# Macaron block: expert-routed softmax attention before and after linear attention

A Trainium2 kernel in raw Bass, and a series of changes to it. Each change is traced through the code, then its result is given.

The kernel passes every sequence through an expert-routed softmax attention of 16 heads, a linear attention step, and the routed attention again; `order` lists these routed passes as p. The loop over n takes one head per trip, so 16 trips make one phase: TensorE computes scores, transposes and products, ScalarE the exponentials and copies, VectorE the maxima and normalisation, GpSimd the block masks and stack copies, and SP the DMAs. Beside the heads, generators wrapped in `Background` are stepped at a pace set by their recorded size: in phase p the prologue of p + 1 (gates, top-2 choice, values), the epilogue of p - 1 (output projection), and the linear attention and layer norm of other passes. All of them are finished before the next phase starts. `put` appends each instruction to its engine's queue with semaphore waits, and the tables `free` and `made` carry the (semaphore, count) pairs by which a buffer is released or declared ready.

## The inputs

The reference program's inputs, by name, type and shape:

~~~text
L0_attn_x: float32 [32, 256, 128]
L0_attn_Wq: float32 [128, 128]
L0_attn_bq: float32 [128]
L0_attn_Wk: float32 [2, 128, 128]
L0_attn_bk: float32 [2, 128]
L0_attn_Wv: float32 [2, 128, 128]
L0_attn_bv: float32 [2, 128]
L0_attn_Wo: float32 [128, 128]
L0_attn_bo: float32 [128]
L0_attn_ln_g: float32 [128]
L0_attn_ln_b: float32 [128]
L0_ffn_Wq: float32 [16, 64, 128]
L0_ffn_Wk: float32 [16, 64, 128]
L0_ffn_Wv: float32 [8, 64, 128]
L0_ffn_Ws: float32 [16, 8, 128]
L0_ffn_Wd: float32 [16, 8, 128]
L0_ffn_Wo: float32 [8, 128, 64]
~~~

## The kernel

This version passes the check below.

~~~python
from contextlib import ExitStack
import concourse.bass as bass
from concourse import mybir
F32 = mybir.dt.float32
F32R = mybir.dt.float32r
ALU = mybir.AluOpType
ACT = mybir.ActivationFunctionType
AX_X = mybir.AxisListType.X
P = 128
TK = 16
EPS = 1e-5
MISC = 3
XRING = 8
LOWEST = -3.0e38
def macaron_kernel(nc, x, WqT, WkT, WvT, WgT, WoT, aWq, aWkv, aWo, b_q, b_kv, b_o, ln_g, ln_b,
                   ident_d, order_d, delta_d, ramp_d, heads_d, out):
    NSEQ, T, C = x.shape
    NT = T // P
    E, DH = WoT.shape[1], WoT.shape[0]
    H = WqT.shape[1] // DH
    HP = H // 2
    NG = T // TK
    NP = 2 * NG
    G2 = 2 * E
    HR = P // G2
    R = H // HR
    QG = 4
    NC = NG // QG
    CH = 2
    NCH = HP // CH
    QRING = 3
    QSCALE = float(DH) ** -0.5
    SSCALE = (1.0 / 512.0) ** 2
    assert C == P and 2 * DH == P and TK * HP == P and TK * E == P and T == 2 * P and H == 16
    ctx = ExitStack()
    with ctx:
        def sb(name, shape, dtype=F32):
            return ctx.enter_context(nc.sbuf_tensor(name, shape, dtype))
        def pb(name, shape):
            return ctx.enter_context(nc.psum_tensor(name, shape, F32))
        ident = sb("ident", [P, P])
        keyorder = sb("keyorder", [P, P])
        delta = sb("delta", [P, TK * E])
        ramp = sb("ramp", [P, E])
        headmask = sb("headmask", [P, P])
        wq = sb("wq", [P, H * DH])
        wk = sb("wk", [P, H * DH])
        wv = sb("wv", [P, E * DH])
        wg = sb("wg", [P, H * G2])
        wo = sb("wo", [P, E, C])
        awq = sb("awq", [P, C])
        awkv = sb("awkv", [P, 4 * C])
        awo = sb("awo", [P, C])
        bq = sb("bq", [P, 1])
        bkv = sb("bkv", [P, 4 * C])
        bo = sb("bo", [P, C])
        lng = sb("lng", [P, 1])
        lnb = sb("lnb", [P, 1])
        X = sb("X", [P, XRING, NT, C])
        XN = sb("XN", [P, 2, NT, C])
        XNT = sb("XNT", [P, 3, T])
        XKT = sb("XKT", [P, 2, T])
        STAT = sb("STAT", [P, 3, NT, 6])
        MV = sb("MV", [P, 3, NT, 2])
        RSTD = sb("RSTD", [P, 3, NT])
        power = sb("power", [P, NT])
        HI = sb("HI", [P, 4, CH, T], F32R)
        LO = sb("LO", [P, 2, CH, T], F32R)
        QS = sb("QS", [P, QRING, CH, 2, T], F32R)
        KS = sb("KS", [P, QRING, CH, 2, T], F32R)
        KL = sb("KL", [P, QRING, CH, T], F32R)
        GE = sb("GE", [2 * G2, T, HP])
        GS = sb("GS", [P, NP, 2, E])
        F1 = sb("F1", [P, NP, 2, E])
        FW = sb("FW", [P, NP, 2, E])
        GM = sb("GM", [P, NP, 2, E])
        MAXV = sb("MAXV", [P, NP * 2])
        MAXR = sb("MAXR", [P, NP * 2])
        SG = sb("SG", [P, NP, E])
        MIX = sb("MIX", [P, 2, NG, E])
        MASK = sb("MASK", [P, 3, NP, E])
        PJ = sb("PJ", [DH, T, E])
        PR = sb("PR", [P, NG, DH])
        BLK = sb("BLK", [P, 2, QG * 2, TK * E])
        MT = sb("MT", [P, 2, NC, QG * HP])
        BT = sb("BT", [P, 2, 2, QG, P])
        VT = sb("VT", [P, T, HP])
        V = sb("V", [P, 2, NT, HP, P])
        PB = sb("PB", [P, 4, NT, T])
        PT = sb("PT", [P, 4, NT, T])
        NMAX = sb("NMAX", [P, 4, NT])
        SUM = sb("SUM", [P, 4, NT])
        RSUM = sb("RSUM", [P, 4, NT])
        AT = sb("AT", [P, 2, T, HP])
        AN = sb("AN", [P, 2, QG, P])
        OT = sb("OT", [P, E, T])
        KV = sb("KV", [P, NT, 4 * C])
        S0 = sb("S0", [P, C])
        ST = sb("ST", [P, C])
        AQ = sb("AQ", [P, T])
        AO = sb("AO", [P, NT, C])
        AON = sb("AON", [P, NT, C])
        AOT = sb("AOT", [P, T])
        psS = [pb(f"psS{i}", [P, NT, T]) for i in range(2)]
        psT = [pb(f"psT{i}", [P, NT, T]) for i in range(2)]
        psO = pb("psO", [P, T])
        psM = [pb(f"psM{i}", [P, 512]) for i in range(MISC)]
        count, handle = {}, {}
        def sem(name):
            handle[name] = ctx.enter_context(nc.semaphore(name))
            count[name] = 0
            return name
        s_const = sem("s_const")
        s_x = [sem(f"s_x{i}") for i in range(XRING)]
        s_move = [sem(f"s_move{i}") for i in range(4)]
        s_hi = sem("s_hi")
        s_stack = sem("s_stack")
        s_out = sem("s_out")
        s_dve = sem("s_dve")
        s_act = sem("s_act")
        s_pool = sem("s_pool")
        s_blk = sem("s_blk")
        s_score = sem("s_score")
        s_max = sem("s_max")
        s_exp = sem("s_exp")
        s_rsum = sem("s_rsum")
        s_norm = sem("s_norm")
        s_pt = sem("s_pt")
        s_ptc = sem("s_ptc")
        s_pv = sem("s_pv")
        s_oc = sem("s_oc")
        s_fill = [sem(f"s_fill{i}") for i in range(MISC)]
        s_free = [sem(f"s_free{i}") for i in range(MISC)]
        queue = {"pe": [], "dve": [], "act": [], "pool": [], "sp": []}
        waited = {}
        def put(engine, step, waits=(), signal=None, by=1):
            for name, value in waits:
                if value > waited.get((engine, name), 0):
                    waited[engine, name] = value
                    queue[engine].append(("wait", name, value))
            queue[engine].append(("do", step, signal, by))
            if signal is not None:
                count[signal] += by
                return signal, count[signal]
        def play(engine, eng):
            for what in queue[engine]:
                if what[0] == "wait":
                    eng.wait_ge(handle[what[1]], what[2])
                else:
                    ins = what[1](eng)
                    if what[2] is not None:
                        ins.then_inc(handle[what[2]], what[3])
        def copy(engine, dst, src, waits, signal, scale=None):
            if engine == "act":
                return put("act", lambda e: e.activation(dst, src, ACT.Copy, scale=scale or 1.0),
                           waits, signal)
            if scale is None:
                return put("dve", lambda e: e.tensor_copy(dst, src), waits, signal)
            return put("dve", lambda e: e.tensor_scalar(dst, src, scale, None, ALU.mult), waits, signal)
        bank_at = [0]
        bank_free = [[] for _ in range(MISC)]
        def fill(steps, waits):
            b = bank_at[0] % MISC
            bank_at[0] += 1
            todo = steps(psM[b])
            for n, step in enumerate(todo):
                last = n == len(todo) - 1
                full = put("pe", step, list(waits) + bank_free[b] if n == 0 else (),
                           s_fill[b] if last else None)
            return b, full
        def drain(b, full, engine, dst, src, waits=(), scale=None):
            m = copy(engine, dst, src, [full, *waits], s_free[b], scale)
            bank_free[b] = [m]
            return m
        load = [0.0]
        def mm(dst, lhsT, rhs, start=True, stop=True):
            columns = max(64, rhs.free_size()) * (1 if lhsT.free_size() > DH else 0.5)
            load[0] += 4 * columns / 2400
            return lambda e: e.matmul(dst, lhsT, rhs, start=start, stop=stop)
        def tr(dst, src):
            k = src.shape[0]
            load[0] += 2 * P / 2400
            return lambda e: e.transpose(dst, src, ident[0:k, 0:k])
        consts = [(ident, ident_d), (keyorder, order_d), (delta, delta_d), (ramp, ramp_d), (headmask, heads_d), (wq, WqT),
                  (wg, WgT), (wk, WkT), (wv, WvT), (awq, aWq), (awkv, aWkv), (awo, aWo)]
        loaded_x = {}
        stored = {}
        def load_x(s):
            waits = [stored[s - XRING]] if s >= XRING else []
            loaded_x[s] = put("sp", lambda e: e.dma_start(X[:, s % XRING], x[s].rearrange("(n p) c -> p n c", p=P)),
                              waits, s_x[s % XRING], 16)
        load_x(0)
        for dst, src in consts:
            put("sp", lambda e, d=dst, s=src: e.dma_start(d[:], s), (), s_const, 16)
        for half in range(2):
            put("sp", lambda e, h=half: e.dma_start(wo[h * DH:(h + 1) * DH], WoT), (), s_const, 16)
        for dst, src in ((bq, b_q), (lng, ln_g), (lnb, ln_b)):
            put("sp", lambda e, d=dst, s=src: e.dma_start(d[:, :], s.rearrange("(p a) -> p a", a=1)), (), s_const, 16)
        for dst, src in ((bkv, b_kv), (bo, b_o)):
            put("sp", lambda e, d=dst, s=src: e.dma_start(d[:, :], s.partition_broadcast(P)), (), s_const, 16)
        const = (s_const, count[s_const])
        put("dve", lambda e: e.tensor_tensor(awq[:, :], awq[:, :], ident[:, :], ALU.add), [const], s_dve)
        for i in range(4):
            resid = put("dve", lambda e, i=i: e.tensor_tensor(awkv[:, i * C:(i + 1) * C], awkv[:, i * C:(i + 1) * C],
                                                              ident[:, :], ALU.add), [], s_dve)
        powers = put("pool", lambda e: e.memset(power[:, :], -0.5), (), s_pool)
        def layernorm(k, src, dst, ready, dst_free):
            for n in range(NT):
                m = put("dve", lambda e, n=n: e.bn_stats(STAT[:, k, n, :], src(n)), ready, s_dve)
            for n in range(NT):
                m = put("dve", lambda e, n=n: e.bn_aggr(MV[:, k, n, :], STAT[:, k, n, :]), [m], s_dve)
            yield
            m = put("pool", lambda e: e.tensor_scalar(RSTD[:, k, :], MV[:, k, :, 1], EPS, None, ALU.add), [m], s_pool)
            m = put("pool", lambda e: e.tensor_tensor(RSTD[:, k, :], RSTD[:, k, :], power[:, :], ALU.pow), [m, powers], s_pool)
            yield
            for n in range(NT):
                m2 = put("dve", lambda e, n=n: e.tensor_scalar(dst(n), src(n), MV[:, k, n, 0:1], RSTD[:, k, n:n + 1],
                                                               ALU.subtract, ALU.mult), [m, *dst_free], s_dve)
            normed[k] = m2
        normed = {}
        x_ready = {}
        free = {}
        made = {}
        def transpose_tokens(k, src, dst):
            b, full = fill(lambda M: [tr(M[:, n * P:(n + 1) * P], src(n)) for n in range(NT)], [normed[k], const])
            return b, full
        stages = []
        clock = [0.0]
        sizes = {}
        class Background:
            LIGHT = 0.1
            def __init__(self, steps, kind, start, end):
                self.steps, self.kind, self.start, self.end = steps, kind, start, end
                self.size, self.at, self.done = sizes.get(kind, 20.0), 0.0, False
            def step(self):
                before = load[0]
                if next(self.steps, "end") == "end":
                    self.done = True
                    sizes[self.kind] = self.at
                self.at += load[0] - before + self.LIGHT
            def due(self, now):
                goal = self.size * (now - self.start) / (self.end - self.start)
                return not self.done and self.at < goal
            def finish(self):
                while not self.done:
                    self.step()
        def choose(p, m):
            o = p % 2
            gall, f1, fw, gm = ([t[:, :, :, :].rearrange("p a b e -> p (a b) e") for t in (GS, F1, FW, GM)])
            shape = [P, 2 * NP, E]
            def over_e(t):
                return t[:, :].unsqueeze(2).to_broadcast(shape)
            ramps = ramp[:, :].unsqueeze(1).to_broadcast(shape)
            sig = put("act", lambda e: e.activation(SG[:, :, :], GS[:, :, 0, :], ACT.Exp, scale=-1.0),
                      [m, *free.get("SG", [])], s_act)
            yield
            def pick(values, m, chosen):
                m = put("dve", lambda e: e.tensor_reduce(MAXV[:, :], values, AX_X, ALU.max), [m], s_dve)
                yield
                m = put("dve", lambda e: e.tensor_tensor(fw, values, over_e(MAXV), ALU.is_equal), [m], s_dve)
                yield
                m = put("dve", lambda e: e.tensor_tensor(fw, fw, ramps, ALU.mult), [m], s_dve)
                yield
                m = put("dve", lambda e: e.tensor_reduce(MAXR[:, :], fw, AX_X, ALU.max), [m], s_dve)
                yield
                m = put("dve", lambda e: e.tensor_tensor(chosen, fw, over_e(MAXR), ALU.is_equal), [m], s_dve)
                made["pick"] = m
                yield
            yield from pick(gall, m, f1)
            m = put("dve", lambda e: e.scalar_tensor_tensor(gm, f1, LOWEST, gall, ALU.mult, ALU.add),
                    [made["pick"]], s_dve)
            yield from pick(gm, m, gm)
            m = made["pick"]
            put("dve", lambda e: e.tensor_tensor(MASK[:, p % 3, :, :], F1[:, :, 1, :], GM[:, :, 1, :], ALU.add),
                [m, *free.get(("MASK", p % 3), [])], s_dve)
            made["MASK", p] = (s_dve, count[s_dve])
            m = put("dve", lambda e: e.tensor_tensor(F1[:, :, 0, :], F1[:, :, 0, :], GM[:, :, 0, :], ALU.add), [m], s_dve)
            yield
            m2 = put("dve", lambda e: e.tensor_scalar(SG[:, :, :], SG[:, :, :], 1.0, None, ALU.add), [sig], s_dve)
            m2 = put("dve", lambda e: e.reciprocal(SG[:, :, :], SG[:, :, :]), [m2, m], s_dve)
            yield
            m = put("dve", lambda e: e.tensor_tensor(MIX[:, :, :, :].rearrange("p a g e -> p g a e"),
                                                     F1[:, :, 0, :].rearrange("p (g a) e -> p g a e", a=2),
                                                     SG[:, :, :].rearrange("p (g a) e -> p g a e", a=2), ALU.mult),
                    [m2], s_dve)
            free["SG"] = [m]
            free["GS"] = [m]
            yield
            mt = put("dve", lambda e: e.transpose(MT[:, :, :, :].rearrange("p a b c -> p (a b c)"),
                                                  MIX[:, :, :, :].rearrange("p a g e -> p (a g e)")),
                     [m, *free.get("MT", [])], s_dve)
            made["MT", p] = mt
            yield
            made["BT", p] = [value_blocks(c, mt) for c in range(2)]
        def norm(p, s):
            if s not in loaded_x:
                load_x(s)
            ready = x_ready.get(s, [loaded_x[s]])
            yield from layernorm(0, lambda n: X[:, s % XRING, n, :], lambda n: XN[:, 0, n, :], ready, free.get("XN0", []))
        def project(c, k):
            p, i = divmod(c, NCH)
            o, ring = p % 2, c % QRING
            w, xt, stack = ((wq, XNT, QS), (wk, XKT, KS))[k]
            hi, lo = HI[:, 2 * k + c % 2, :, :], (LO[:, c % 2, :, :], KL[:, ring, :, :])[k]
            scale = (QSCALE, 1.0)[k]
            stack_free = free.get(("QK", ring), [])
            b, full = fill(lambda M: [mm(M[:, j * T:(j + 1) * T], w[:, (CH * i + j) * P:(CH * i + j + 1) * P], xt[:, o, :])
                                      for j in range(CH)], made["XT", p])
            free["XNT" if k == 0 else "XKT", o] = [full]
            src = psM[b][:, :].rearrange("p (j t) -> p j t", j=CH)
            hi32 = hi.bitcast(F32)
            m = put("act", lambda e: e.activation(hi, src, ACT.Copy, scale=scale),
                    [full, *free.get(("HI", k, c % 2), [])], s_hi)
            low = put("dve", lambda e: e.scalar_tensor_tensor(lo, src, scale, hi32, ALU.mult, ALU.subtract),
                      [m, *(stack_free if k else free.get(("LO", c % 2), []))], s_free[b])
            bank_free[b] = [low]
            both = stack[:, ring, :, :, :]
            cp = put("pool", lambda e: e.tensor_copy(both, hi32.unsqueeze(2).to_broadcast([P, CH, 2, T])),
                     [m, *stack_free], s_stack)
            for par in range(2):
                own, other = slice(par * DH, par * DH + DH), slice(DH - par * DH, 2 * DH - par * DH)
                moved = (LO[own, c % 2, :, :], hi[own])[k]
                dma = put("sp", lambda e, par=par, other=other, moved=moved:
                          e.dma_start(stack[other, ring, :, par, :].bitcast(F32), moved.bitcast(F32)),
                          [low, cp], s_move[2 * k + c % 2], 16)
            free["HI", k, c % 2] = [low, cp, dma]
            if k == 0:
                free["LO", c % 2] = [dma]
            made["QK"[k], c] = [low, cp, dma]
        def prologue(p, s):
            o = p % 2
            b, full = transpose_tokens(0, lambda n: XN[:, 0, n, :], None)
            free["XN0"] = [full]
            xnt = drain(b, full, "act", XNT[:, o, :], psM[b][:, 0:T], free.get(("XNT", o), []))
            b, full = fill(lambda M: [(lambda e, n=n: e.transpose(M[:, n * P:(n + 1) * P], XN[:, 0, n, :], keyorder[:, :]))
                                      for n in range(NT)], [normed[0], const])
            free["XN0"] = [full]
            xkt = drain(b, full, "dve", XKT[:, o, :], psM[b][:, 0:T], free.get(("XKT", o), []))
            made["XT", p] = [xnt, xkt]
            yield
            b, full = fill(lambda M: [mm(M[:, r * T:(r + 1) * T], wg[:, r * P:(r + 1) * P], XNT[:, o, :])
                                      for r in range(R)], [xnt])
            for q in range(HR // 2):
                ge = drain(b, full, "act", GE[:, :, q::HR // 2].rearrange("p t r -> p r t"),
                           psM[b][q * 2 * G2:(q + 1) * 2 * G2, :].rearrange("p (r t) -> p r t", r=R), free.get("GE", []))
            yield
            pj = []
            for i in range(2):
                b, full = fill(lambda M: [mm(M[:, j * T:(j + 1) * T], wv[:, (2 * i + j) * P:(2 * i + j + 1) * P], XKT[:, o, :])
                                          for j in range(2)], [xkt])
                for half in range(2):
                    src = psM[b][half * DH:(half + 1) * DH, :].rearrange("p (j t) -> p j t", j=2)
                    dst = PJ[:, :, 4 * i + half:4 * i + half + 3:2].rearrange("p t j -> p j t")
                    m = drain(b, full, ("act", "dve")[i], dst, src, free.get("PJ", []))
                pj.append(m)
                yield
            for i in range(2):
                half = NG // 2
                b, full = fill(lambda M: [tr(M[:, g * DH:(g + 1) * DH],
                                             PJ[:, (i * half + g) * TK:(i * half + g + 1) * TK, :].rearrange("d t e -> d (t e)"))
                                          for g in range(half)], pj)
                pr = drain(b, full, "act", PR[:, i * half:(i + 1) * half, :],
                           psM[b][:, :].rearrange("p (g d) -> p g d", d=DH), free.get("PR", []))
                yield
            free["PJ"] = [full]
            b, full = fill(lambda M: [tr(M[:, g * 2 * G2:(g + 1) * 2 * G2], GE[:, g * TK:(g + 1) * TK, :].rearrange("p t h -> p (t h)"))
                                      for g in range(NG)], [ge])
            free["GE"] = [full]
            m = drain(b, full, "act", GS[:, :, :, :].rearrange("p a b e -> p (a b e)"), psM[b][:, :], free.get("GS", []))
            chain = Background(choose(p, m), "choose", clock[0], clock[0] + 5)
            stages.append(chain)
            yield
            chain.finish()
            mt = made["MT", p]
            bt = made["BT", p]
            for c in range(NC):
                b, full = fill(lambda M: [mm(M[par * DH:(par + 1) * DH, k * P:(k + 1) * P], PR[:, c * QG + k, :],
                                             BT[:, c % 2, par, k, :]) for k in range(QG) for par in range(2)], [bt[c], pr])
                free["BT", c % 2] = [full]
                free["PR"] = [full]
                if c + 2 < NC:
                    bt.append(value_blocks(c + 2, mt))
                made["VT", c] = drain(b, full, ("act", "dve")[c % 2], VT[:, c * QG * TK:(c + 1) * QG * TK, :],
                                      psM[b][:, :].rearrange("p (t h) -> p t h", h=HP), free.get("VT", []))
                yield
            free["MT"] = [bt[-1]]
            for i in range(4):
                jt, hp0 = i // 2, 4 * (i % 2)
                b, full = fill(lambda M: [tr(M[:, j * P:(j + 1) * P], VT[:, jt * P:(jt + 1) * P, hp0 + j]) for j in range(4)],
                               [made["VT", a] for a in range(NC)])
                made["V", p, i] = drain(b, full, ("act", "dve")[i % 2], V[:, o, jt, hp0:hp0 + 4, :],
                                        psM[b][:, :].rearrange("p (j t) -> p j t", j=4), free.get(("V", o), []))
                yield
            free["VT"] = [full]
        def value_blocks(b, ready):
            shape = [P, QG, TK, HP]
            d4 = delta[:, :].rearrange("p (t h) -> p t h", h=HP).unsqueeze(1).to_broadcast(shape)
            for par in range(2):
                dst = BT[:, b % 2, par, :, :].rearrange("p k (t h) -> p k t h", h=HP)
                gates = MT[:, par, b, :].rearrange("p (k h) -> p k h", h=HP).unsqueeze(2).to_broadcast(shape)
                m = put("pool", lambda e, dst=dst, gates=gates: e.tensor_tensor(dst, gates, d4, ALU.mult),
                        [ready, const, *free.get(("BT", b % 2), [])], s_blk)
            return m
        def blocks(c, gates, ready):
            shape = [P, QG * 2, TK, E]
            dst = BLK[:, c % 2, :, :].rearrange("p a (t e) -> p a t e", e=E)
            g4 = gates.unsqueeze(2).to_broadcast(shape)
            d4 = delta[:, :].rearrange("p (t e) -> p t e", e=E).unsqueeze(1).to_broadcast(shape)
            return put("pool", lambda e: e.tensor_tensor(dst, g4, d4, ALU.mult),
                       [ready, const, *free.get(("BLK", c % 2), [])], s_blk)
        def epilogue(p, s, attention):
            o = p % 2
            def mask_blocks(c):
                return blocks(c, MASK[:, p % 3, c * QG * 2:(c + 1) * QG * 2, :], made["MASK", p])
            blk = [mask_blocks(c) for c in range(2)]
            yield
            an = [None] * NC
            for c in range(NC + 1):
                if c < NC:
                    b, full = fill(lambda M: [tr(M[:, j * P:(j + 1) * P],
                                                 AT[:, o, (c * QG + j) * TK:(c * QG + j + 1) * TK, :].rearrange("p t h -> p (t h)"))
                                              for j in range(QG)], [made["AT", p]])
                    an[c] = drain(b, full, ("act", "dve")[c % 2], AN[:, c % 2, :, :],
                                  psM[b][:, :].rearrange("p (j t) -> p j t", j=QG), free.get(("AN", c % 2), []))
                    if c == NC - 1:
                        free["AT", o] = [full]
                    yield
                if c > 0:
                    a = c - 1
                    b, full = fill(lambda M: [mm(M[par * DH:(par + 1) * DH, g * P:(g + 1) * P],
                                                 AN[:, a % 2, g, par * DH:(par + 1) * DH], BLK[:, a % 2, 2 * g + par, :])
                                              for g in range(QG) for par in range(2)], [an[a], blk[a]])
                    free["AN", a % 2] = [full]
                    free["BLK", a % 2] = [full]
                    if a + 2 < NC:
                        blk.append(mask_blocks(a + 2))
                    n = QG * TK
                    made["OT", a] = drain(b, full, ("act", "dve")[a % 2],
                                          OT[:, :, a * n:(a + 1) * n].rearrange("p e t -> p t e"),
                                          psM[b][:, :].rearrange("p (t e) -> p t e", e=E), free.get("OT", []))
                    yield
            free["MASK", p % 3] = [blk[-1]]
            b, full = fill(lambda M: [mm(M[:, n * C:(n + 1) * C], OT[:, e, n * P:(n + 1) * P], wo[:, e, :], e == 0, e == E - 1)
                                      for n in range(NT) for e in range(E)], [made["OT", a] for a in range(NC)])
            free["OT"] = [full]
            xs = X[:, s % XRING, :, :].rearrange("p n c -> p (n c)")
            m = put("dve", lambda e, b=b: e.scalar_tensor_tensor(xs, psM[b][:, 0:NT * C], 0.5, xs, ALU.mult, ALU.add),
                    [full], s_free[b])
            bank_free[b] = [m]
            x_ready[s] = [m]
            yield
            if not attention:
                stored[s] = put("sp", lambda e: e.dma_start(out[s].rearrange("(n p) c -> p n c", p=P), X[:, s % XRING]),
                                [m], s_out, 16)
        def attend(s):
            xs = X[:, s % XRING, :, :].rearrange("p n c -> p (n c)")
            m, = x_ready[s]
            yield from layernorm(1, lambda n: X[:, s % XRING, n, :], lambda n: XN[:, 1, n, :], [m], free.get("XN1", []))
            yield
            b, full = transpose_tokens(1, lambda n: XN[:, 1, n, :], None)
            free["XN1"] = [full]
            xnt = drain(b, full, "act", XNT[:, 2, :], psM[b][:, 0:T], free.get("XNT1", []))
            yield
            for n in range(NT):
                b, full = fill(lambda M: [mm(M[:, :], XNT[:, 2, n * P:(n + 1) * P], awkv[:, :])], [xnt, resid])
                kv = put("dve", lambda e, b=b, n=n: e.tensor_tensor(KV[:, n, :], psM[b][:, :], bkv[:, :], ALU.add),
                         [full, *free.get("KV", [])], s_free[b])
                bank_free[b] = [kv]
                yield
            b, full = fill(lambda M: [mm(M[:, 0:T], awq[:, :], XNT[:, 2, :])], [xnt, resid])
            free["XNT1"] = [full]
            aq = put("dve", lambda e, b=b: e.tensor_scalar(AQ[:, :], psM[b][:, 0:T], bq[:, 0:1], None, ALU.add),
                     [full, *free.get("AQ", [])], s_free[b])
            bank_free[b] = [aq]
            yield
            b, full = fill(lambda M: [mm(M[:, k * C:(k + 1) * C], KV[:, n, k * C:(k + 1) * C], KV[:, n, (2 + k) * C:(3 + k) * C],
                                         n == 0, n == NT - 1) for k in range(2) for n in range(NT)], [kv])
            free["KV"] = [full]
            m = put("dve", lambda e, b=b: e.scalar_tensor_tensor(S0[:, :], psM[b][:, 0:C], SSCALE, headmask[:, :],
                                                                 ALU.mult, ALU.mult), [full], s_dve)
            m = put("dve", lambda e, b=b: e.tensor_tensor(ST[:, :], psM[b][:, C:2 * C], S0[:, :], ALU.mult),
                    [m, *free.get("ST", [])], s_free[b])
            bank_free[b] = [m]
            yield
            b, full = fill(lambda M: [mm(M[:, n * C:(n + 1) * C], AQ[:, n * P:(n + 1) * P], ST[:, :]) for n in range(NT)],
                           [aq, m])
            free["ST"] = free["AQ"] = [full]
            m = drain(b, full, "act", AO[:, :, :], psM[b][:, 0:NT * C].rearrange("p (n c) -> p n c", n=NT),
                      free.get("AO", []))
            yield
            yield from layernorm(2, lambda n: AO[:, n, :], lambda n: AON[:, n, :], [m], free.get("AON", []))
            free["AO"] = [normed[2]]
            yield
            b, full = transpose_tokens(2, lambda n: AON[:, n, :], None)
            free["AON"] = [full]
            m = put("dve", lambda e, b=b: e.tensor_scalar(AOT[:, :], psM[b][:, 0:T], lng[:, 0:1], lnb[:, 0:1], ALU.mult, ALU.add),
                    [full, *free.get("AOT", [])], s_free[b])
            bank_free[b] = [m]
            yield
            b, full = fill(lambda M: [mm(M[:, n * C:(n + 1) * C], AOT[:, n * P:(n + 1) * P], awo[:, :]) for n in range(NT)], [m])
            free["AOT"] = [full]
            m = put("dve", lambda e, b=b: e.tensor_tensor(xs, psM[b][:, 0:NT * C], xs, ALU.add), [full], s_free[b])
            bank_free[b] = [m]
            xn = X[:, s % XRING, :, :]
            m = put("pool", lambda e: e.tensor_tensor(xn, xn, bo[:, :].unsqueeze(1).to_broadcast([P, NT, C]), ALU.add),
                    [m], s_pool)
            x_ready[s] = [m]
        score_free = [[], []]
        pt_free = [[], []]
        o_free = []
        pb_free = [[] for _ in range(4)]
        ptb_free = [[] for _ in range(4)]
        maxed, normed_head, copied = {}, {}, {}
        exped = {}
        def scores(n):
            p, h = divmod(n, H)
            par, r, c, j = h % 2, n % 4, n // (2 * CH), h // 2 % CH
            ring, own = c % QRING, slice(par * DH, par * DH + DH)
            for it in range(NT):
                q = QS[:, ring, j, par, it * P:(it + 1) * P]
                put("pe", lambda e, it=it, q=q: e.matmul(psS[n % 2][:, it, :], q, KS[:, ring, j, par, :], start=True, stop=False),
                    [*made["Q", c], *made["K", c], *score_free[n % 2]] if it == 0 else ())
                m = put("pe", lambda e, it=it, q=q: e.matmul(psS[n % 2][:, it, :], q[own], KL[own, ring, j, :], start=False, stop=True),
                        (), s_score if it == NT - 1 else None)
            if h % (2 * CH) == 2 * CH - 1:
                free["QK", ring] = [m]
            maxed[n] = put("dve", lambda e: e.tensor_reduce(NMAX[:, r, :], psS[n % 2][:, :, :], AX_X, ALU.max, negate=True),
                           [m], s_max)
        def exponentials(n):
            r = n % 4
            for it in range(NT):
                m = put("act", lambda e, it=it: e.activation(PB[:, r, it, :], psS[n % 2][:, it, :], ACT.Exp,
                                                            bias=NMAX[:, r, it:it + 1], accum_out=SUM[:, r, it:it + 1]),
                        [maxed[n], *pb_free[r]], s_exp)
            score_free[n % 2] = exped[n] = [m]
        def normalise(n):
            r = n % 4
            m = put("dve", lambda e: e.reciprocal(RSUM[:, r, :], SUM[:, r, :]), exped[n], s_rsum)
            for it in range(NT):
                m2 = put("dve", lambda e, it=it: e.tensor_scalar(PB[:, r, it, :], PB[:, r, it, :], RSUM[:, r, it:it + 1],
                                                                 None, ALU.mult), [m], s_norm)
            normed_head[n] = m2
        def turn(n):
            r = n % 4
            steps = [tr(psT[n % 2][:, jt, it * P:(it + 1) * P], PB[:, r, it, jt * P:(jt + 1) * P])
                     for it in range(NT) for jt in range(NT)]
            for k, step in enumerate(steps):
                m = put("pe", step, [normed_head[n], *pt_free[n % 2]] if k == 0 else (), s_pt if k == 3 else None)
            pb_free[r] = [m]
            m = copy("act", PT[:, n % 4, :, :], psT[n % 2][:, :, :], [m, *ptb_free[n % 4]], s_ptc)
            pt_free[n % 2] = [m]
            copied[n] = m
        def product(n):
            p, h = divmod(n, H)
            o, hp = p % 2, h // 2
            vs = [made["V", p, 2 * jt + hp // 4] for jt in range(NT)]
            for jt in range(NT):
                for par in range(2):
                    first = jt == par == 0
                    last = jt == NT - 1 and par == 1
                    m = put("pe", mm(psO[par * DH:(par + 1) * DH, :], V[:, o, jt, hp, par * DH:(par + 1) * DH],
                                     PT[:, (n + par) % 4, jt, :], jt == 0, jt == NT - 1),
                            [copied[n], copied[n + 1], *vs, *o_free] if first else (), s_pv if last else None)
            ptb_free[n % 4] = ptb_free[(n + 1) % 4] = [m]
            if h == H - 2:
                free["V", o] = [m]
            m = put("act", lambda e: e.activation(AT[:, o, :, hp], psO[:, :], ACT.Copy), [m, *free.get(("AT", o), [])], s_oc)
            o_free[:] = [m]
            made["AT", p] = m
        LEAD = 4
        order = [(s, True) for s in range(min(LEAD, NSEQ))]
        for s in range(NSEQ):
            order.append((s, False))
            if s + LEAD < NSEQ:
                order.append((s + LEAD, True))
        if NSEQ < LEAD:
            raise ValueError("too few sequences")
        for first in (norm(0, order[0][0]), prologue(0, order[0][0]), norm(1, order[1][0])):
            for _ in first:
                pass
        total = len(order) * H
        for c in range(2):
            for k in range(2):
                project(c, k)
        scores(0)
        exponentials(0)
        for n in range(total + 5):
            clock[0] = n
            p, h = divmod(n, H)
            if h == 0 and p + 1 < len(order):
                stages.append(Background(prologue(p + 1, order[p + 1][0]), "prologue", n, n + H - 0.75))
            if h == H - 4 and p + 2 < len(order):
                for w in stages:
                    if w.kind == "attend":
                        w.finish()
                stages.append(Background(norm(p + 2, order[p + 2][0]), "norm", n, n + 3))
            if h == 0 and 2 <= p and order[p - 2][1]:
                stages.append(Background(attend(order[p - 2][0]), "attend", n, n + H - 5))
            if h == 3 and 0 < p <= len(order):
                stages.append(Background(epilogue(p - 1, *order[p - 1]), order[p - 1][1], n, n + H - 3.75))
            def background(now):
                while any([w.due(now) for w in stages]):
                    for w in list(stages):
                        if w.due(now):
                            w.step()
            if n + 1 < total:
                if (n + 1) % H == 0:
                    for w in stages:
                        w.finish()
                    stages.clear()
                scores(n + 1)
            c = (n + 6) // (2 * CH)
            if 2 <= c < total // (2 * CH) and (n + 6) % (2 * CH) < 2:
                project(c, (n + 6) % 2)
            background(n + 0.25)
            if n < total:
                normalise(n)
            background(n + 0.5)
            if n + 1 < total:
                exponentials(n + 1)
            if 2 <= n <= total + 1:
                turn(n - 2)
            background(n + 0.75)
            if n >= 4 and (n - 4) % 2 == 0 and n - 4 < total:
                product(n - 4)
            background(n + 1)
        for w in stages:
            w.finish()
        queue["sp"].append(("wait", s_out, count[s_out]))
        block = ctx.enter_context(nc.Block())
        @block.sync
        def _(eng):
            play("sp", eng)
        @block.tensor
        def _(eng):
            play("pe", eng)
        @block.vector
        def _(eng):
            play("dve", eng)
        @block.scalar
        def _(eng):
            play("act", eng)
        @block.gpsimd
        def _(eng):
            play("pool", eng)
def kernel(**inputs):
    import numpy as np
    import concourse.bacc as bacc
    from concourse.bass_utils import run_bass_kernel_spmd
    a = {k: np.asarray(v) for k, v in inputs.items()}
    x = a["L0_attn_x"]
    n, t, c = x.shape
    h, dh = a["L0_ffn_Wq"].shape[:2]
    e = a["L0_ffn_Wv"].shape[0]
    head = 8
    one = np.float32(1)
    row, col = np.arange(P)[:, None], np.arange(P)[None, :]
    arrays = {
        "x": x,
        "WqT": a["L0_ffn_Wq"].reshape(h * dh, c).T,
        "WkT": a["L0_ffn_Wk"].reshape(h * dh, c).T,
        "WvT": a["L0_ffn_Wv"].reshape(e * dh, c).T,
        "WgT": np.concatenate([a["L0_ffn_Ws"], a["L0_ffn_Wd"]], axis=1).reshape(h * 2 * e, c).T,
        "WoT": a["L0_ffn_Wo"].transpose(2, 0, 1),
        "aWq": a["L0_attn_Wq"],
        "aWkv": np.concatenate([*a["L0_attn_Wk"], *a["L0_attn_Wv"]], axis=1),
        "aWo": a["L0_attn_Wo"],
        "b_q": a["L0_attn_bq"],
        "b_kv": np.concatenate([*a["L0_attn_bk"], *a["L0_attn_bv"]]),
        "b_o": a["L0_attn_bo"],
        "ln_g": a["L0_attn_ln_g"],
        "ln_b": a["L0_attn_ln_b"],
        "ident": np.where(row == col, one, 0 * one),
        "order": (lambda r: np.where(((r // 64) * 64 + (r % 4) * 16 + (r // 4 % 4) * 4 + r // 16 % 4) == col, one, 0 * one))(row),
        "delta": np.where(row // 8 == col // 8, one, 0 * one),
        "ramp": np.broadcast_to(np.arange(e, 0, -1, dtype=np.float32), (P, e)),
        "heads": np.where(row // head == col // head, one, 0 * one),
    }
    arrays = {k: np.ascontiguousarray(v) for k, v in arrays.items()}
    nc = bacc.Bacc("TRN2", target_bir_lowering=False, num_devices=1)
    args = [nc.dram_tensor(f"in_{k}", v.shape, mybir.dt.from_np(v.dtype), kind="ExternalInput").ap()
            for k, v in arrays.items()]
    out = nc.dram_tensor("out", x.shape, F32, kind="ExternalOutput").ap()
    macaron_kernel(nc, *args, out)
    r = run_bass_kernel_spmd(nc, [{f"in_{k}": v for k, v in arrays.items()}], core_ids=[0])
    return r.results[0]["out"]
~~~

## The check

Each version is built for the chip and then run in the instruction-level simulator with its race detector on. The run must end, and the outputs must be finite and agree with the reference within bounds. A version can fail by a data race (a PSUM bank conflict among them), a semaphore race, a deadlock, NaN or inf, wrong values, a read of memory that it has not written, or a refusal by the build. The simulator fills memory that was never written with NaN and refuses most reads of bytes that still belong to an earlier tile.

## Change 1, to the kernel above

This one passes the check and is taken as given; some later changes start from it.

~~~diff
--- before.py
+++ after.py
@@ -439,7 +439,7 @@
                                           OT[:, :, a * n:(a + 1) * n].rearrange("p e t -> p t e"),
                                           psM[b][:, :].rearrange("p (t e) -> p t e", e=E), free.get("OT", []))
                     yield
-            free["MASK", p % 3] = [blk[-1]]
+            free["MASK", o] = [blk[-1]]
             b, full = fill(lambda M: [mm(M[:, n * C:(n + 1) * C], OT[:, e, n * P:(n + 1) * P], wo[:, e, :], e == 0, e == E - 1)
                                       for n in range(NT) for e in range(E)], [made["OT", a] for a in range(NC)])
             free["OT"] = [full]
~~~

## Change 2, on top of change 1

~~~diff
--- before.py
+++ after.py
@@ -411,7 +411,7 @@
         def epilogue(p, s, attention):
             o = p % 2
             def mask_blocks(c):
-                return blocks(c, MASK[:, p % 3, c * QG * 2:(c + 1) * QG * 2, :], made["MASK", p])
+                return blocks(c, MASK[:, o, c * QG * 2:(c + 1) * QG * 2, :], made["MASK", p])
             blk = [mask_blocks(c) for c in range(2)]
             yield
             an = [None] * NC
~~~

The change makes mask_blocks in epilogue read MASK at slot `o` (p % 2), with choose still writing slot p % 3 of three. Two things are to be checked: whether the slot that mask_blocks reads for each p holds the mask that choose wrote for that same p, and whether `made["MASK", p]` and the `free` entries order every write of the slot read against that read.

choose of 2 writes slot 2, while epilogue of 2 reads slot 0, into which choose of 3 put its mask one phase earlier. The epilogues of p = 2 to 5 read another pass's mask. That fault shows only when outputs are compared, after the run.

choose of p and epilogue of p - 2 share a phase and meet in one slot at p = 6 and p = 7. Epilogue 4, the first of its kind, is paced by the default 20.0 and files its release by h = 6.75. Epilogue 5 has the recorded size 9.53 over 12.25 heads from h = 3; 6.02 units precede its filing, so it files at h = 10.75. `chain.finish()` has 6.89 of prologue's 12.81 units before it, over 15.25 heads, so choose of 7 queues its write to slot 1 at h = 8.25 and finds only epilogue 3's release.

Chunk 2 of epilogue 5 was put on Pool at h = 4.5. PE waits for `blk[2]` only in the a = 2 fill, queued after the write; DVE's newest OT drain stands behind `blk[1]`. Nothing orders the write after that read.

Verdict: it fails with a data race.

Result: the version failed with a data race.

~~~text
RaceCondition: Single-core race (core 0)
WRITE(MASK) without proper synchronization with prior op READ(MASK) which is Pool instruction #175, but this WRITE is only synchronized with Pool instructions through #174.
Prior Instruction I-56520 :  PL TensorTensor wait:S[s_fill2]>=84 out=[dt.float32@BLK_set:[[2048, 128], [1, 1024]]] in=[dt.float32@MASK_set+384:[[768, 128], [8, 8], [0, 16], [1, 8]], dt.float32@delta_set:[[128, 128], [0, 8], [1, 128]]] op=AluOpType.mult  update:S[s_blk]++1
Current Instruction I-32844 : DVE TensorTensor wait:S[s_dve]>=235 out=[dt.float32@MASK_set+256:[[768, 128], [1, 256]]] in=[dt.float32@F1_set+8:[[512, 128], [16, 32], [1, 8]], dt.float32@GM_set+8:[[512, 128], [16, 32], [1, 8]]] op=AluOpType.add  update:S[s_dve]++1
~~~

## Change 3, on top of change 1

~~~diff
--- before.py
+++ after.py
@@ -78,7 +78,7 @@
         MAXR = sb("MAXR", [P, NP * 2])
         SG = sb("SG", [P, NP, E])
         MIX = sb("MIX", [P, 2, NG, E])
-        MASK = sb("MASK", [P, 3, NP, E])
+        MASK = sb("MASK", [P, 2, NP, E])
         PJ = sb("PJ", [DH, T, E])
         PR = sb("PR", [P, NG, DH])
         BLK = sb("BLK", [P, 2, QG * 2, TK * E])
@@ -271,8 +271,8 @@
                     [made["pick"]], s_dve)
             yield from pick(gm, m, gm)
             m = made["pick"]
-            put("dve", lambda e: e.tensor_tensor(MASK[:, p % 3, :, :], F1[:, :, 1, :], GM[:, :, 1, :], ALU.add),
-                [m, *free.get(("MASK", p % 3), [])], s_dve)
+            put("dve", lambda e: e.tensor_tensor(MASK[:, o, :, :], F1[:, :, 1, :], GM[:, :, 1, :], ALU.add),
+                [m, *free.get(("MASK", o), [])], s_dve)
             made["MASK", p] = (s_dve, count[s_dve])
             m = put("dve", lambda e: e.tensor_tensor(F1[:, :, 0, :], F1[:, :, 0, :], GM[:, :, 0, :], ALU.add), [m], s_dve)
             yield
@@ -411,7 +411,7 @@
         def epilogue(p, s, attention):
             o = p % 2
             def mask_blocks(c):
-                return blocks(c, MASK[:, p % 3, c * QG * 2:(c + 1) * QG * 2, :], made["MASK", p])
+                return blocks(c, MASK[:, o, c * QG * 2:(c + 1) * QG * 2, :], made["MASK", p])
             blk = [mask_blocks(c) for c in range(2)]
             yield
             an = [None] * NC
~~~

The change cuts MASK from three slots to two and indexes its write, its read and its release lookup by `o`. Two things are to be checked: whether epilogue of p - 2 has queued its last MASK read and filed `free["MASK", o]` before choose of p looks that entry up, and whether each mask_blocks read finds the mask of its own p still in the slot.

choose of p and epilogue of p - 2 are stepped in the same phase, and `free["MASK", o]` is filed only after epilogue's loop over c. For p = 2, epilogue 0 is paced by the default 20.0 and files by h = 6.75. For p = 3, epilogue 1 has the recorded size 9.53 over 12.25 heads from h = 3, and 6.02 units come before the filing, so it falls at h = 10.75. Prologue has 6.89 of its 12.81 units before `chain.finish()`, over 15.25 heads, so the write of `MASK[:, o, :, :]` is queued at h = 8.25. No odd epilogue has filed by then, and the lookup returns an empty list.

Slot 1 still has readers: epilogue 1 put chunk 2 on Pool at h = 4.5 and chunk 3 at h = 6.5. DVE has queued the OT drain of a = 1, which stands behind `blk[1]`; PE takes up `blk[2]` only in the a = 2 fill, queued after the write. The DVE write of slot 1 is unordered against the chunk 2 read, which can meet pass 3's mask in place of its own.

Verdict: it fails with a data race.

Result: the version failed with a data race.

~~~text
RaceCondition: Single-core race (core 0)
WRITE(MASK) without proper synchronization with prior op READ(MASK) which is Pool instruction #72, but this WRITE is only synchronized with Pool instructions through #71.
Prior Instruction I-56294 :  PL TensorTensor wait:S[s_fill2]>=32 out=[dt.float32@BLK_set:[[2048, 128], [1, 1024]]] in=[dt.float32@MASK_set+384:[[512, 128], [8, 8], [0, 16], [1, 8]], dt.float32@delta_set:[[128, 128], [0, 8], [1, 128]]] op=AluOpType.mult  update:S[s_blk]++1
Current Instruction I-31944 : DVE TensorTensor wait:S[s_dve]>=104 out=[dt.float32@MASK_set+256:[[512, 128], [1, 256]]] in=[dt.float32@F1_set+8:[[512, 128], [16, 32], [1, 8]], dt.float32@GM_set+8:[[512, 128], [16, 32], [1, 8]]] op=AluOpType.add  update:S[s_dve]++1
~~~

## Change 4, to the kernel above

~~~diff
--- before.py
+++ after.py
@@ -12,6 +12,7 @@
 MISC = 3
 XRING = 8
 LOWEST = -3.0e38
+WINDOWS = (4, 6, 1, 5)
 def macaron_kernel(nc, x, WqT, WkT, WvT, WgT, WoT, aWq, aWkv, aWo, b_q, b_kv, b_o, ln_g, ln_b,
                    ident_d, order_d, delta_d, ramp_d, heads_d, out):
     NSEQ, T, C = x.shape
@@ -64,7 +65,6 @@
         MV = sb("MV", [P, 3, NT, 2])
         RSTD = sb("RSTD", [P, 3, NT])
         power = sb("power", [P, NT])
-        HI = sb("HI", [P, 4, CH, T], F32R)
         LO = sb("LO", [P, 2, CH, T], F32R)
         QS = sb("QS", [P, QRING, CH, 2, T], F32R)
         KS = sb("KS", [P, QRING, CH, 2, T], F32R)
@@ -114,7 +114,6 @@
         s_x = [sem(f"s_x{i}") for i in range(XRING)]
         s_move = [sem(f"s_move{i}") for i in range(4)]
         s_hi = sem("s_hi")
-        s_stack = sem("s_stack")
         s_out = sem("s_out")
         s_dve = sem("s_dve")
         s_act = sem("s_act")
@@ -244,8 +243,8 @@
             def finish(self):
                 while not self.done:
                     self.step()
-        def choose(p, m):
-            o = p % 2
+        def choose(p):
+            m = made["GS", p]
             gall, f1, fw, gm = ([t[:, :, :, :].rearrange("p a b e -> p (a b) e") for t in (GS, F1, FW, GM)])
             shape = [P, 2 * NP, E]
             def over_e(t):
@@ -301,33 +300,28 @@
             p, i = divmod(c, NCH)
             o, ring = p % 2, c % QRING
             w, xt, stack = ((wq, XNT, QS), (wk, XKT, KS))[k]
-            hi, lo = HI[:, 2 * k + c % 2, :, :], (LO[:, c % 2, :, :], KL[:, ring, :, :])[k]
+            both, lo = stack[:, ring, :, :, :], (LO[:, c % 2, :, :], KL[:, ring, :, :])[k]
             scale = (QSCALE, 1.0)[k]
             stack_free = free.get(("QK", ring), [])
             b, full = fill(lambda M: [mm(M[:, j * T:(j + 1) * T], w[:, (CH * i + j) * P:(CH * i + j + 1) * P], xt[:, o, :])
                                       for j in range(CH)], made["XT", p])
             free["XNT" if k == 0 else "XKT", o] = [full]
             src = psM[b][:, :].rearrange("p (j t) -> p j t", j=CH)
-            hi32 = hi.bitcast(F32)
-            m = put("act", lambda e: e.activation(hi, src, ACT.Copy, scale=scale),
-                    [full, *free.get(("HI", k, c % 2), [])], s_hi)
-            low = put("dve", lambda e: e.scalar_tensor_tensor(lo, src, scale, hi32, ALU.mult, ALU.subtract),
+            m = put("act", lambda e: e.activation(both, src.unsqueeze(2).to_broadcast([P, CH, 2, T]), ACT.Copy, scale=scale),
+                    [full, *stack_free], s_hi)
+            low = put("dve", lambda e: e.scalar_tensor_tensor(lo, src, scale, both[:, :, 0, :].bitcast(F32), ALU.mult, ALU.subtract),
                       [m, *(stack_free if k else free.get(("LO", c % 2), []))], s_free[b])
             bank_free[b] = [low]
-            both = stack[:, ring, :, :, :]
-            cp = put("pool", lambda e: e.tensor_copy(both, hi32.unsqueeze(2).to_broadcast([P, CH, 2, T])),
-                     [m, *stack_free], s_stack)
             for par in range(2):
                 own, other = slice(par * DH, par * DH + DH), slice(DH - par * DH, 2 * DH - par * DH)
-                moved = (LO[own, c % 2, :, :], hi[own])[k]
+                moved = (LO[own, c % 2, :, :], both[own, :, par, :])[k]
                 dma = put("sp", lambda e, par=par, other=other, moved=moved:
-                          e.dma_start(stack[other, ring, :, par, :].bitcast(F32), moved.bitcast(F32)),
-                          [low, cp], s_move[2 * k + c % 2], 16)
-            free["HI", k, c % 2] = [low, cp, dma]
+                          e.dma_start(both[other, :, par, :].bitcast(F32), moved.bitcast(F32)),
+                          [low], s_move[2 * k + c % 2], 16)
             if k == 0:
                 free["LO", c % 2] = [dma]
-            made["QK"[k], c] = [low, cp, dma]
-        def prologue(p, s):
+            made["QK"[k], c] = [low, dma]
+        def prologue(p):
             o = p % 2
             b, full = transpose_tokens(0, lambda n: XN[:, 0, n, :], None)
             free["XN0"] = [full]
@@ -363,14 +357,14 @@
                            psM[b][:, :].rearrange("p (g d) -> p g d", d=DH), free.get("PR", []))
                 yield
             free["PJ"] = [full]
+            made["PR", p] = pr
             b, full = fill(lambda M: [tr(M[:, g * 2 * G2:(g + 1) * 2 * G2], GE[:, g * TK:(g + 1) * TK, :].rearrange("p t h -> p (t h)"))
                                       for g in range(NG)], [ge])
             free["GE"] = [full]
             m = drain(b, full, "act", GS[:, :, :, :].rearrange("p a b e -> p (a b e)"), psM[b][:, :], free.get("GS", []))
-            chain = Background(choose(p, m), "choose", clock[0], clock[0] + 5)
-            stages.append(chain)
-            yield
-            chain.finish()
+            made["GS", p] = m
+        def values(p):
+            o, pr = p % 2, made["PR", p]
             mt = made["MT", p]
             bt = made["BT", p]
             for c in range(NC):
@@ -575,7 +569,7 @@
                 order.append((s + LEAD, True))
         if NSEQ < LEAD:
             raise ValueError("too few sequences")
-        for first in (norm(0, order[0][0]), prologue(0, order[0][0]), norm(1, order[1][0])):
+        for first in (norm(0, order[0][0]), prologue(0), choose(0), values(0), norm(1, order[1][0])):
             for _ in first:
                 pass
         total = len(order) * H
@@ -584,15 +578,24 @@
                 project(c, k)
         scores(0)
         exponentials(0)
+        W = WINDOWS
+        def finish(kind):
+            for w in stages:
+                if w.kind == kind:
+                    w.finish()
         for n in range(total + 5):
             clock[0] = n
             p, h = divmod(n, H)
             if h == 0 and p + 1 < len(order):
-                stages.append(Background(prologue(p + 1, order[p + 1][0]), "prologue", n, n + H - 0.75))
+                stages.append(Background(prologue(p + 1), "prologue", n, n + W[0]))
+            if h == W[0] and p + 1 < len(order):
+                finish("prologue")
+                stages.append(Background(choose(p + 1), "choose", n, n + W[1]))
+            if h == W[0] + W[1] and p + 1 < len(order):
+                finish("choose")
+                stages.append(Background(values(p + 1), "values", n + W[2], n + W[2] + W[3]))
             if h == H - 4 and p + 2 < len(order):
-                for w in stages:
-                    if w.kind == "attend":
-                        w.finish()
+                finish("attend")
                 stages.append(Background(norm(p + 2, order[p + 2][0]), "norm", n, n + 3))
             if h == 0 and 2 <= p and order[p - 2][1]:
                 stages.append(Background(attend(order[p - 2][0]), "attend", n, n + H - 5))
~~~

The change removes HI and the Pool copy, has ScalarE write both stack copies directly, and splits prologue into prologue, choose and values with windows from WINDOWS. Two things are to be checked: whether the ScalarE write and the DVE read of `both` precede the DMAs that overwrite its other halves, and whether GS, PR, MT, BT and V are produced and released in order across the three stages.

In project, ScalarE writes all of `both` after `full` and `stack_free`; `low` on DVE waits for that write and reads `both[:, :, 0, :]`; each DMA waits for `[low]`, hence for both. Move 0 overwrites partitions 64-127 of copy 0, move 1 partitions 0-63 of copy 1. With k = 1 their sources are the opposite halves, so neither touches the other's source. scores waits for `[low, dma]`, where dma counts both moves. The same semaphore serves c + 2 next, whose PE fill is queued behind scores(4c), so counts never mix.

In phase p, `finish("prologue")` at h = 4 leaves `made["GS", p + 1]` and `made["PR", p + 1]`. `finish("choose")` at h = 10 leaves the MT and BT entries, and values starts at h = 11 and is finished at h = 15. GS is released in choose, PR, BT and MT in values, all before the next phase looks them up. V slot (p + 1) % 2 is released by product of head 14 of p - 1, queued at h = 2, and product of p + 1 starts a phase later.

Verdict: it passes the check.

Result: the version passed the check.

## Change 5, to the kernel above

~~~diff
--- before.py
+++ after.py
@@ -78,7 +78,7 @@
         MAXR = sb("MAXR", [P, NP * 2])
         SG = sb("SG", [P, NP, E])
         MIX = sb("MIX", [P, 2, NG, E])
-        MASK = sb("MASK", [P, 3, NP, E])
+        MASK = sb("MASK", [P, 2, NP, E])
         PJ = sb("PJ", [DH, T, E])
         PR = sb("PR", [P, NG, DH])
         BLK = sb("BLK", [P, 2, QG * 2, TK * E])
@@ -303,7 +303,6 @@
             w, xt, stack = ((wq, XNT, QS), (wk, XKT, KS))[k]
             hi, lo = HI[:, 2 * k + c % 2, :, :], (LO[:, c % 2, :, :], KL[:, ring, :, :])[k]
             scale = (QSCALE, 1.0)[k]
-            stack_free = free.get(("QK", ring), [])
             b, full = fill(lambda M: [mm(M[:, j * T:(j + 1) * T], w[:, (CH * i + j) * P:(CH * i + j + 1) * P], xt[:, o, :])
                                       for j in range(CH)], made["XT", p])
             free["XNT" if k == 0 else "XKT", o] = [full]
@@ -312,20 +311,18 @@
             m = put("act", lambda e: e.activation(hi, src, ACT.Copy, scale=scale),
                     [full, *free.get(("HI", k, c % 2), [])], s_hi)
             low = put("dve", lambda e: e.scalar_tensor_tensor(lo, src, scale, hi32, ALU.mult, ALU.subtract),
-                      [m, *(stack_free if k else free.get(("LO", c % 2), []))], s_free[b])
+                      [m, *free.get(("LO", k, c % 2), [])], s_free[b])
             bank_free[b] = [low]
-            both = stack[:, ring, :, :, :]
-            cp = put("pool", lambda e: e.tensor_copy(both, hi32.unsqueeze(2).to_broadcast([P, CH, 2, T])),
-                     [m, *stack_free], s_stack)
+            stack_free = free.get(("QK", ring), [])
             for par in range(2):
                 own, other = slice(par * DH, par * DH + DH), slice(DH - par * DH, 2 * DH - par * DH)
+                cp = put("pool", lambda e, par=par, own=own: e.tensor_copy(stack[own, ring, :, par, :], hi32[own]),
+                         [m, *stack_free], s_stack)
                 moved = (LO[own, c % 2, :, :], hi[own])[k]
-                dma = put("sp", lambda e, par=par, other=other, moved=moved:
-                          e.dma_start(stack[other, ring, :, par, :].bitcast(F32), moved.bitcast(F32)),
-                          [low, cp], s_move[2 * k + c % 2], 16)
+                dma = put("sp", lambda e, par=par, other=other, moved=moved: e.dma_start(stack[other, ring, :, par, :], moved),
+                          [m, low, *stack_free], s_move[c % 2], 16)
             free["HI", k, c % 2] = [low, cp, dma]
-            if k == 0:
-                free["LO", c % 2] = [dma]
+            free["LO", k, c % 2] = [dma] if k == 0 else stack_free
             made["QK"[k], c] = [low, cp, dma]
         def prologue(p, s):
             o = p % 2
@@ -411,7 +408,7 @@
         def epilogue(p, s, attention):
             o = p % 2
             def mask_blocks(c):
-                return blocks(c, MASK[:, p % 3, c * QG * 2:(c + 1) * QG * 2, :], made["MASK", p])
+                return blocks(c, MASK[:, o, c * QG * 2:(c + 1) * QG * 2, :], made["MASK", p])
             blk = [mask_blocks(c) for c in range(2)]
             yield
             an = [None] * NC
~~~

The change cuts MASK to two slots, reads it at `o`, splits project's Pool copy by parity, drops the DMA bitcasts, rekeys the LO and KL releases and puts Q and K moves on `s_move[c % 2]`. Two things are to be checked: whether choose's `MASK[:, p % 3]` stays inside MASK and matches epilogue's slot, and whether each awaited `s_move` count proves the intended DMA has landed.

`MASK` has two slots, while choose names `MASK[:, p % 3, :, :]`, index 2 at p = 2, and mask_blocks reads slot `o`. That is a fault, but the index sits in a lambda on the "dve" queue, evaluated only by `play("dve", eng)`; `play("sp", eng)` under `@block.sync` comes first.

For c = 0 the Q moves bring `s_move[0]` to 16 and 32, the K moves to 48 and 64. K increments could help fill 32, but scores(0) also waits for 64, which needs all four moves, and the PE fill of project(2, 0), the next user, is queued behind it. The count 64 covers the reads of scores(0), but the wait for 32 by itself does not prove that the two Q moves have landed.

The DMA line itself is now `e.dma_start(stack[other, ring, :, par, :], moved)`. QS, KS, LO and HI are all declared `F32R`, and no bitcast remains on that line. The Trainium skill's page "DMA: Bandwidth & Descriptors" says that a float32r source is read as float32, so a float32r destination always casts, and that only GpSimd may issue a casting DMA, enforced at build time. The first such move, LO to QS in project(0, 0), is issued from SP, so the build stops there.

Verdict: the build refuses it.

Result: the version was refused by the build.

~~~text
ValueError: only gpsimd can initiate dmas that cast (dtypes that differ, or float32r to float32r), but attempted to cast in_=AP(tensor=SBTensorHandle(name='LO', shape=VecI64([128, 2, 2, 256]), dtype=dt.float32r, base_partition=0, manual_sbuf_range=None, manual_base_name=None, donated_from=None), offset=0, ap=[[1024, 64], [256, 2], [1, 256]], const_val=None, runtime_checks=(), dep_tracking_offset=None) to out=AP(tensor=SBTensorHandle(name='QS', shape=VecI64([128, 3, 2, 2, 256]), dtype=dt.float32r, base_partition=0, manual_sbuf_range=None, manual_base_name=None, donated_from=None), offset=196608, ap=[[3072, 64], [512, 2], [1, 256]], const_val=None, runtime_checks=(), dep_tracking_offset=None)
  line 628, in macaron_kernel: @block.sync
  line 630, in _: play("sp", eng)
  line 150, in play: ins = what[1](eng)
[cut]
~~~

## Change 6, on top of change 1

~~~diff
--- before.py
+++ after.py
@@ -78,7 +78,7 @@
         MAXR = sb("MAXR", [P, NP * 2])
         SG = sb("SG", [P, NP, E])
         MIX = sb("MIX", [P, 2, NG, E])
-        MASK = sb("MASK", [P, 3, NP, E])
+        MASK = sb("MASK", [P, 2, NP, E])
         PJ = sb("PJ", [DH, T, E])
         PR = sb("PR", [P, NG, DH])
         BLK = sb("BLK", [P, 2, QG * 2, TK * E])
@@ -271,8 +271,8 @@
                     [made["pick"]], s_dve)
             yield from pick(gm, m, gm)
             m = made["pick"]
-            put("dve", lambda e: e.tensor_tensor(MASK[:, p % 3, :, :], F1[:, :, 1, :], GM[:, :, 1, :], ALU.add),
-                [m, *free.get(("MASK", p % 3), [])], s_dve)
+            put("dve", lambda e: e.tensor_tensor(MASK[:, o, :, :], F1[:, :, 1, :], GM[:, :, 1, :], ALU.add),
+                [m, *free.get(("MASK", o), [])], s_dve)
             made["MASK", p] = (s_dve, count[s_dve])
             m = put("dve", lambda e: e.tensor_tensor(F1[:, :, 0, :], F1[:, :, 0, :], GM[:, :, 0, :], ALU.add), [m], s_dve)
             yield
@@ -314,15 +314,13 @@
             low = put("dve", lambda e: e.scalar_tensor_tensor(lo, src, scale, hi32, ALU.mult, ALU.subtract),
                       [m, *(stack_free if k else free.get(("LO", c % 2), []))], s_free[b])
             bank_free[b] = [low]
-            both = stack[:, ring, :, :, :]
-            cp = put("pool", lambda e: e.tensor_copy(both, hi32.unsqueeze(2).to_broadcast([P, CH, 2, T])),
-                     [m, *stack_free], s_stack)
             for par in range(2):
                 own, other = slice(par * DH, par * DH + DH), slice(DH - par * DH, 2 * DH - par * DH)
+                cp = put("pool", lambda e, par=par, own=own: e.tensor_copy(stack[own, ring, :, par, :], hi32[own]),
+                         [m, *stack_free], s_stack)
                 moved = (LO[own, c % 2, :, :], hi[own])[k]
-                dma = put("sp", lambda e, par=par, other=other, moved=moved:
-                          e.dma_start(stack[other, ring, :, par, :].bitcast(F32), moved.bitcast(F32)),
-                          [low, cp], s_move[2 * k + c % 2], 16)
+                dma = put("sp", lambda e, par=par, other=other, moved=moved: e.dma_start(stack[other, ring, :, par, :].bitcast(F32), moved.bitcast(F32)),
+                          [m, low, *stack_free], s_move[2 * k + c % 2], 16)
             free["HI", k, c % 2] = [low, cp, dma]
             if k == 0:
                 free["LO", c % 2] = [dma]
@@ -411,7 +409,7 @@
         def epilogue(p, s, attention):
             o = p % 2
             def mask_blocks(c):
-                return blocks(c, MASK[:, p % 3, c * QG * 2:(c + 1) * QG * 2, :], made["MASK", p])
+                return blocks(c, MASK[:, o, c * QG * 2:(c + 1) * QG * 2, :], made["MASK", p])
             blk = [mask_blocks(c) for c in range(2)]
             yield
             an = [None] * NC
~~~

The change gives MASK two slots indexed by `o` throughout, splits project's Pool copy by parity, and makes each stack DMA wait on `m`, `low` and `stack_free` instead of `cp`. Two things are to be checked: whether epilogue of p - 2 files `free["MASK", o]` before choose of p looks it up, and whether the Pool copies and DMAs write disjoint stack halves that scores waits for.

In the phase of p = 2, `chain.finish()` falls due at h = 8.25 (6.89 of prologue's 12.81 units, over 15.25 heads). Epilogue 1 files its release at h = 10.75 (6.02 of 9.53 units, over 12.25 heads from h = 3). choose of 3 finds no entry for slot 1: a fault, but only from n = 32 on.

Each Pool copy writes `stack[own, ring, :, par, :]` and each DMA `stack[other, ring, :, par, :]`, four disjoint quarters. scores waits for `[low, cp, dma]`, so this place holds.

The copy for par = 1 starts at partition 64, and the race detector counts the cores from an instruction's first partition, so core 0 takes 64-79. The `ALU.pow` of norm(1), queued shortly before, spans 128 partitions and has 64-79 on core 4. The Trainium skill's "GPSIMD Engine Reference" says that a core starts the next instruction once its own share is done. In project(0, 0) `stack_free` is empty, and `m` follows the XT of pass 0, not that pow. Two cores can read one group of sixteen partitions at once, a hazard to the race detector, before the loop and so before the MASK fault.

Verdict: it fails with a data race.

Result: the version failed with a data race.

~~~text
RaceCondition: Serialization hazard (Pool instruction with Q7 core 4 reading SBUF partitions 64-79 then Pool instruction with Q7 core 0 reading SBUF partitions 64-79): the earlier instruction is Pool instruction #18 and engine Pool is only synchronized with Pool instructions through #17 when the current instruction issues; two Q7 cores both reading, or both writing, the same 16 SBUF partitions at the same time can corrupt data and hang the Pool engine (seen on trn2 hardware). Make the Pool engine wait for the earlier instruction's completion before it issues the current one.
Earlier instruction:
I-56442 :  PL TensorTensor wait:S[s_pool]>=4 out=[dt.float32@RSTD_set:[[6, 128], [1, 2]]] in=[dt.float32@RSTD_set:[[6, 128], [1, 2]], dt.float32@power_set:[[2, 128], [1, 2]]] op=AluOpType.pow  update:S[s_pool]++1
Current instruction:
[cut]
~~~
